# A change to a kernel

A Trainium2 kernel in raw Bass. Each change is traced through the code before it is run; then its result is given, and at the end why.

## The inputs

The reference program's inputs, by name, type and shape:

~~~text
L0_attn_x: float32 [4, 512, 256]
L0_attn_W_K: float32 [16, 128, 256]
L0_attn_W_Q: float32 [16, 128, 256]
L0_attn_W_V: float32 [16, 128, 256]
L0_attn_W_O: float32 [256, 2048]
L0_ffn_weight: float32 [256, 256]
L0_ffn_bias: float32 [256]
L1_attn_in_proj_w: float32 [256, 8512]
L1_attn_conv_w: float32 [4352, 4]
L1_attn_conv_b: float32 [4352]
L1_attn_dt_bias: float32 [64]
L1_attn_A_log: float32 [64]
L1_attn_D_param: float32 [64]
L1_attn_norm_w: float32 [4096]
L1_attn_out_proj_w: float32 [4096, 256]
L1_ffn_gate_w: float32 [704, 256]
L1_ffn_up_w: float32 [704, 256]
L1_ffn_down_w: float32 [256, 704]
L1_ffn_gate_s: float32 [704]
L1_ffn_up_s: float32 [704]
L1_ffn_down_s: float32 [256]
~~~

## The kernel

This version passes the check below. Parts that the changes do not touch are left out, as marked.

~~~python
from contextlib import ExitStack
import concourse.bass as bass
from concourse import mybir
F32 = mybir.dt.float32
BF16 = mybir.dt.bfloat16
F32R = mybir.dt.float32r
ALU = mybir.AluOpType
ACT = mybir.ActivationFunctionType
AX_X = mybir.AxisListType.X
P = 128
EPS = 1e-5
TAPS = 4
def two_layers(nc, x, wqkv, wo_t, w0, b0, w_pair, w_out, w_bc, w_dt, conv_par, dt_bias, a_log,
               d_col, norm_col, gate_t, up_t, down_t, gate_s, up_s, down_s, out):
    NB, S, D = x.shape
    NH = wqkv.shape[0]
    NT = S // P
    KT = D // P
    NPAIR = w_pair.shape[0]
# ... lines 20 to 30 left out
    with ExitStack() as ctx:
# ... lines 32 to 35 left out
        bank = [ctx.enter_context(nc.psum_tensor(f"bank{i}", [P, 512], F32)) for i in range(3)]
# ... lines 37 to 43 left out
        after = sb("after", [P, P])
# ... lines 45 to 47 left out
        w0_sb = sb("w0_sb", [P, KT, D])
        w0_abs = sb("w0_abs", [P, KT])
        w0_sign = sb("w0_sign", [P, KT, D])
        w0_t = sb("w0_t", [P, KT, D])
        b0_bc = sb("b0_bc", [P, D])
        wbc_sb = sb("wbc_sb", [P, KT, 2 * P])
        wdt_sb = sb("wdt_sb", [P, KT, MH])
# ... lines 55 to 59 left out
        gu_r = sb("gu_r", [P, 2, KT, F], F32R)
# ... lines 61 to 66 left out
        xn_t = sb("xn_t", [P, KT, W])
# ... lines 68 to 72 left out
        raw = sb("raw", [P, 2, 3 * KT * P])
        w_r = sb("w_r", [P, 2, 2, 3, KT, P], F32R)
# ... lines 75 to 77 left out
        xn_r = sb("xn_r", [P, 2, KT, W], F32R)
# ... lines 79 to 104 left out
        xn_next_at = ((KT * F, 8 * W + KT * F), (9 * W + KT * F, 8 * W))
        def xn_next(i, k):
            return place_r[:, xn_next_at[i][k]:xn_next_at[i][k] + W]
        gu_low = [place_r[:, at:at + KT * F].rearrange("p (k f) -> p k f", k=KT) for at in (0, 8 * W)]
        gu_raw = place[:, 5 * W:5 * W + 2 * KT * F].rearrange("p (m k f) -> p m k f", m=2, k=KT)
# ... lines 110 to 150 left out
        s_q_done = sem("q_done")
        s_v_done = sem("v_done")
        s_k_done = sem("k_done")
        s_q_ev = sem("q_ev")
        s_k_ev = sem("k_ev")
        s_v_ev = sem("v_ev")
# ... lines 157 to 183 left out
        s_taps_done = sem("taps_done")
# ... lines 185 to 274 left out
        gu_kept = nc.dram_tensor("gu_kept", [2, P, KT * F], F32, kind="Internal").ap()
        out_split = nc.dram_tensor("out_split", [NPAIR, P, D], F32, kind="Internal").ap()
        def first(b):
            return isinstance(b, int) and b == 0
# ... lines 279 to 292 left out
        DVE_CREDITS = ((s_k_ev, 1), (s_v_ev, 1), (s_pt_a, 1), (s_pt_b, 1), (s_z_ev, 1), (s_x2_done, 1), (s_gate_ready, 1),
# ... lines 294 to 305 left out
        def _(sp):
# ... lines 307 to 348 left out
            def next_heads(b, par):
                sp.wait_ge(s_w_used, b * NPAIR + NPAIR - 1 + par)
                if par == 1:
                    sp.wait_ge(s_xn_lo, (b * 2 + 3) * KT)
                    for i in range(2):
                        for k in range(KT):
                            sp.dma_start(xn_r[:, i, k, :].bitcast(F32), xn_next(i, k).bitcast(F32)).then_inc(s_xn_copied, 16)
# ... lines 356 to 365 left out
            def grow_load(b, n, par):
                if not first(b) or not isinstance(n, int) or n > 0:
# ... lines 368 to 389 left out
            def first_sequence():
                with sp.Fori(1, NH // 2) as i:
# ... lines 392 to 408 left out
                def pair(n, par, after, ahead, deep, begin=False):
                    if ahead:
                        spread_load(0, n + 2, par)
                    if not begin:
# ... lines 413 to 420 left out
                for n in range(2):
                    pair(n, n, True, True, True, begin=True)
                with sp.Fori(1, NPAIR // 2 - 2) as i:
# ... lines 424 to 435 left out
            def sequence(b, last):
                with sp.Fori(1, NH // 2) as i:
                    for par in range(2):
                        sp.wait_ge(s_k_done, b * NH + i * 2 + par - 1)
# ... lines 440 to 450 left out
                if not last:
# ... lines 452 to 457 left out
                with sp.Fori(0, NPAIR // 2 - 1) as i:
# ... lines 459 to 464 left out
                for par in range(2):
                    if not last:
# ... lines 467 to 474 left out
            for dst, src in early:
                sp.dma_start(dst, src).then_inc(s_loads, 16)
            for dst, src in late:
                sp.dma_start(dst, src).then_inc(s_late, 16)
# ... lines 479 to 484 left out
        def _(pool):
# ... lines 486 to 540 left out
            def normalised(b, begin=False):
                rstd_of(b * 3, 0, NT)
                if not begin:
                    x_bias(b)
            def x_bias(b):
                if first(b):
# ... lines 547 to 553 left out
            def sequence(b, last):
                if first(b):
                    with pool.Fori(1, NH // 2) as i:
# ... lines 557 to 564 left out
                for d in range(KT):
                    pool.tensor_tensor(xn_r[:, 1, d, 0:W - P], xn_t[:, d, 0:W - P], xn_r[:, 0, d, 0:W - P].bitcast(F32), ALU.subtract)
                pool.wait_ge(s_xn_hi, b * 2 + 2)
                for d in range(KT):
                    pool.tensor_tensor(xn_r[:, 1, d, W - P:W], xn_t[:, d, W - P:W], xn_r[:, 0, d, W - P:W].bitcast(F32),
                                       ALU.subtract).then_inc(s_xn_lo, 1)
                if first(b):
                    split_low(NH, 0, 2 * D)
                    split_low(NH + 1, 1, 2 * D)
                if not last:
                    normalised(b + 1)
                    xn_low(b * 2 + 2, xn_next(1, 0), xn_next(0, 0), 0)
                    pool.wait_ge(s_ffn_up, (b + 1) * FT)
                    if first(b):
                        pool.wait_ge(s_gu_saved, 32)
                    xn_low(b * 2 + 2, xn_next(1, 1), xn_next(0, 1), 1)
                def pair(n, par, ahead, before=1):
# ... lines 582 to 585 left out
                    if ahead and first(b):
# ... lines 587 to 589 left out
                if first(b):
# ... lines 591 to 596 left out
                with pool.Fori(1, NPAIR // 2 - 2) as i:
# ... lines 598 to 604 left out
                if not last:
# ... lines 606 to 608 left out
            normalised(0, begin=True)
# ... lines 610 to 618 left out
        def _(pe):
# ... lines 620 to 635 left out
            def turn_norm(g, tiles, banks):
                pe.wait_ge(s_ln_xn, g + 1)
                for d in range(KT):
# ... lines 639 to 641 left out
            def xn_now(i, k):
                return xn_r[:, i, k, :]
            def project(o, par, m, lows=None, src=xn_now):
                for k in range(KT):
                    if lows is not None:
                        pe.wait_ge(s_xn_lo, lows + k + 1)
                    ins = mm3(o, lambda i: w_r[:, par, i, m, k, :], lambda i: src(i, k), k == 0, k == KT - 1)
                return ins
            def w_wait(b, slot, par):
                if first(b):
                    pe.wait_ge(s_w_ready, slot + 3)
                else:
                    pe.wait_ge(w_fetched[par], ((b - 1) * SLOTS + slot - par + 2) * 8)
            def project_qk(b, h, par, lows=None, src=xn_now):
                N = b * NH + h
                w_wait(b, h, par)
                pe.wait_ge(s_v_ev, N + 1 - par)
                project(bank[0][:], par, 0, lows, src).then_inc(s_q_done, 1)
                pe.wait_ge(s_k_ev, N + 1)
                project(bank[1][:], par, 1, src=src).then_inc(s_k_done, 1)
            def project_v(b, j, par, bk):
                if first(b):
                    pe.wait_ge(s_w_ready, j + 4 - par)
                else:
                    for half in range(2):
                        pe.wait_ge(v_fetched[half], ((b - 1) * NH + j - par + 2) * 8)
                pe.wait_ge(s_q_ev, b * NH + j + 1)
                for x in range(NT // 2):
                    t = par * (NT // 2) + x
                    for k in range(KT):
                        ins = mm3(bank[bk][:, x * D:(x + 1) * D].rearrange("p (a e) -> p a e", a=2),
                                  lambda i: xn_r[:, i, k, t * P:(t + 1) * P], lambda i: w_r[:, :, i, 2, k, :], k == 0, k == KT - 1)
                ins.then_inc(s_v_done, 1)
            def score(b, h, par):
# ... lines 676 to 679 left out
                mm3_late(bank[2][:], lambda i: q_r[:, i, 3 * P:4 * P], lambda i: k_r[:, i, :], s_k_ev, N + 2).then_inc(s_scores_done, 1)
# ... lines 681 to 684 left out
            def turn_probs(b, h, par):
                N = b * NH + h
                pe.wait_ge(s_norm_done, N + 1)
                if not first(b):
                    pe.wait_ge(s_ms_ready, b)
                pe.wait_ge(s_pt_a, N + 1)
                if par == 0:
                    pe.wait_ge(s_v_ev, N + 2)
# ... lines 693 to 706 left out
            def weigh_values(b, h, par):
# ... lines 708 to 711 left out
                pe.wait_ge(s_v_ev, N + 3 - par)
# ... lines 713 to 721 left out
            def turn_w0():
                pe.wait_ge(s_setup_dve, 3)
                for o in range(KT):
                    for k in range(KT):
# ... lines 726 to 728 left out
            def attention_out(b):
                for t, begun in ((2, 0), (0, NH - 2), (1, NH - 2), (3, 0)):
# ... lines 731 to 737 left out
                    if first(b) and t == 2:
                        turn_w0()
                    for k in range(KT):
                        ins = mm(bank[t][:, 0:D], lhsT=xn_t[:, k, t * P:(t + 1) * P], rhs=w0_t[:, k, :],
                                 start=False, stop=(k == KT - 1))
                    ins.then_inc(s_attn_out, 1)
            def ffn_hidden(b, f):
                m = P if f < FT - 1 else FR
                pe.wait_ge(s_ffn_hid, b * FT + f + 1)
                for g, done in ((0, s_ffn_gate), (1, s_ffn_up)):
                    o = bank[FFN_BANKS[f % 2][g]][0:m, :]
                    for k in range(KT):
                        ins = mm3(o, lambda i: (gu_low[g][:, k, f * P:f * P + m] if i else gu_r[:, g, k, f * P:f * P + m]),
                                  lambda i: xn_r[:, i, k, :], k == 0, k == KT - 1)
# ... lines 752 to 764 left out
            def mamba_start(b, last):
                def steps(tiles):
                    for t in tiles:
                        for k in range(KT):
                            ins = mm(bank[2][:, t * MH:(t + 1) * MH], lhsT=xn_t[:, k, t * P:(t + 1) * P], rhs=wdt_sb[:, k, :],
                                     start=(k == 0), stop=(k == KT - 1))
                    return ins
                def b_or_c(i, t0, t1):
                    for k in range(KT):
                        ins = mm(bank[i][:, t0 * P:t1 * P], lhsT=wbc_sb[:, k, i * P:(i + 1) * P], rhs=xn_t[:, k, t0 * P:t1 * P],
                                 start=(k == 0), stop=(k == KT - 1))
# ... lines 776 to 788 left out
                pe.wait_ge(s_xn_lo, (b * 2 + 2) * KT)
                if first(b):
# ... lines 791 to 801 left out
                             start=True, stop=True)
                ins.then_inc(s_cum_done, 1)
                ffn_hidden(b, 2)
                pe.wait_ge(s_conv_silu, b * (NPAIR + 2) + 2)
                for t in range(NT):
                    ins = pe.transpose(bank[0][:, t * P:(t + 1) * P], b_t[:, t * P:(t + 1) * P], ident[:])
                ins.then_inc(s_b_turned, 1)
                pe.wait_ge(s_conv_silu, b * (NPAIR + 2) + 3)
                for t in range(NT):
                    ins = mm(bank[1][:, t * P:(t + 1) * P], lhsT=b_t[:, t * P:(t + 1) * P], rhs=c_t[:, t * P:(t + 1) * P],
                             start=True, stop=True)
                ins.then_inc(s_cb_done, 1)
                pe.wait_ge(s_cum_ev, b + 1)
                for t in range(NT):
                    ins = pe.transpose(bank[6][:, t * P:(t + 1) * P], neg_cum[:, t * P:(t + 1) * P], ident[:])
                ins.then_inc(s_cum_turned, 1)
                ffn_hidden(b, 3)
                pe.wait_ge(s_cb_ev, b + 1)
                project_x(b, 0, 0)
                ffn_hidden(b, 4)
                pe.wait_ge(s_cum_t_ready, b + 1)
                pe.wait_ge(s_b_ev, b + 1)
                if not last:
                    turn_norm(b * 3 + 3, range(NT), (6, 0)).then_inc(s_ln_turned, 1)
                ffn_hidden(b, 5)
                if not last:
                    pe.wait_ge(s_ln_xnt, b * 2 + 3)
                project_gate(b, 0, 0)
                project_x(b, 1, 1)
                if not last:
                    pe.wait_ge(s_xnt_half, b * 2 + 3)
                pe.wait_ge(s_dec_ready, b + 1)
                ffn_down(b)
            def project_x(b, n, par):
                N = b * NPAIR + n
                w_wait(b, NH + n, par)
                pe.wait_ge(s_taps_done, N + b * 2 + 2)
                project(bank[1][:], par, 1).then_inc(s_xc_done, 1)
            def project_gate(b, n, par):
                pe.wait_ge(s_gate_ready, b * NPAIR + n + 1)
                project(bank[0][:], par, 0).then_inc(s_w_used, 1)
            def turn_x(b, n, par):
                N = b * NPAIR + n
                pe.wait_ge(s_conv_silu, N + b * 2 + 4)
                for t in range(NT):
                    ins = pe.transpose(bank[2][:, t * P:(t + 1) * P], xs[:, par, t * P:(t + 1) * P], ident[:])
                ins.then_inc(s_x_turned, 1)
            def make_states(b, n, par):
                N = b * NPAIR + n
                pe.wait_ge(s_xw_ready, N + 1)
                pe.wait_ge(s_state_ev, N + 1)
                for c in range(NT - 1):
                    ins = mm(bank[2][:, c * P:(c + 1) * P], lhsT=b_sb[:, c, :], rhs=x_w[:, c, :], start=True, stop=True)
                ins.then_inc(s_state_done, 1)
            def off_block(b, n, par):
                N = b * NPAIR + n
                pe.wait_ge(s_carried, (N + 1) * 4)
                pe.wait_ge(s_c_grow, N + 1)
                for c in range(1, NT):
                    for h in range(2):
                        ins = mm(bank[5][h * HD:(h + 1) * HD, c * P:(c + 1) * P], lhsT=state[:, c - 1, h * HD:(h + 1) * HD],
                                 rhs=c_grow[:, par, h, (c - 1) * P:c * P], start=False, stop=True, skip_group_check=True)
                ins.then_inc(s_off_done, 1)
            def in_block(b, n, par):
                N = b * NPAIR + n
                pe.wait_ge(s_mix_ready, N + 2)
                pe.wait_ge(s_xdt_ready, N + 2)
                pe.wait_ge(s_hid_ready, N + 1)
                for c in range(NT):
                    for h in range(2):
                        ins = mm(bank[5][h * HD:(h + 1) * HD, c * P:(c + 1) * P], lhsT=x_dt[:, par, c, h * HD:(h + 1) * HD],
                                 rhs=mix[:, par, h, c * P:(c + 1) * P], start=(c == 0), stop=(c == 0), skip_group_check=True)
            def project_out(b, n, par, begin, last):
                N = b * NPAIR + n
                pe.wait_ge(s_hid_ready, N + 2)
                if first(b):
                    pe.wait_ge(s_out_ready, n + 3)
                else:
                    pe.wait_ge(out_fetched[par], (N - NPAIR - par + 2) * 8)
                for t in range(NT):
# ... lines 882 to 902 stand in the diff
                pe.wait_ge(s_late, 16 * N_LATE)
                pe.wait_ge(s_v_ev, (b + 1) * NH + 1)
                pe.wait_ge(s_z_ev, (b + 1) * NH - 1)
                out_heads(0, range(NH - 2))
                turn_probs(b, NH - 1, 1)
                pe.wait_ge(s_k_ev, (b + 1) * NH + 1)
                out_heads(1, range(NH - 2))
                weigh_values(b, NH - 1, 1)
                attention_out(b)
                mamba_start(b, last)
                def pair(n, par, more, ahead, before=2):
                    if more:
# ... lines 915 to 924 stand in the diff
                        pe.wait_ge(s_res_ready, b + 1)
                    if before > 0:
                        project_out(b, n - 1, 1 - par, isinstance(n, int) and n == 1, False)
                    in_block(b, n, par)
                    off_block(b, n, par)
                    if more:
                        make_states(b, n + 1, 1 - par)
                make_states(b, 0, 0)
                pair(0, 0, True, True, before=0)
                pair(1, 1, True, True, before=1)
                with pe.Fori(1, NPAIR // 2 - 1) as i:
                    for par in range(2):
                        pair(i * 2 + par, par, True, True)
                pair(NPAIR - 2, 0, True, False)
                pair(NPAIR - 1, 1, False, False)
                if not last:
                    pe.wait_ge(s_xn_copied, (b + 1) * 64)
                    project_v(b + 1, 0, 0, 0)
                if not last:
                    pe.wait_ge(s_state_ev, (b + 1) * NPAIR + 1)
                    score(b + 1, 0, 0)
                    pe.wait_ge(s_v_ev, (b + 1) * NH + 2)
                project_out(b, NPAIR - 1, 1, False, True)
                pe.wait_ge(s_summed, (b + 1) * (NPAIR + 1) - (1 if last else 0))
                pe.wait_ge(s_hid_ready, (b + 1) * NPAIR + 1)
                if last:
                    pe.wait_ge(s_squared, (b + 1) * NPAIR + 1)
                for t in range(NT):
                    ins = mm(bank[5][:, t:t + 1], lhsT=sumsq[:, t * P:(t + 1) * P], rhs=ones[:, 0:1], start=True, stop=not last)
                    if last:
                        ins = mm(bank[5][:, t:t + 1], lhsT=square[:, t * P:(t + 1) * P], rhs=ones[:, 0:1], start=False, stop=True)
                ins.then_inc(s_ss_done, 1)
# ... lines 957 to 963 stand in the diff
            sequence(0, False)
            for b in range(1, NB - 1):
                sequence(b, False)
            sequence(NB - 1, True)
        @block.scalar
        def _(act):
            for free, n in ACT_CREDITS:
                act.sem_inc(free, n)
            A = act.activation
            def copy_out(dst, src, done):
                A(dst, src, ACT.Copy).then_inc(done, 1)
            def high_out(dst, src, ready, count, done):
                act.wait_ge(ready, count)
                A(dst, src, ACT.Copy).then_inc(done, 1)
            def qk_high(b, h, copied=None):
                N = b * NH + h
                act.wait_ge(s_q_done, N + 1)
                A(q_r[:, 0, :], bank[0][:], ACT.Copy, scale=SCALE).then_inc(s_q_hi, 1)
                if copied is not None:
                    act.wait_ge(s_xn_copied, copied)
                high_out(k_r[:, 0, :], bank[1][:], s_k_done, N + 1, s_k_hi)
            def v_high(b, j, par, bk):
                high_out(v_r[:, :, 0, par * 2:par * 2 + 2, :], v_half(bk), s_v_done, b * NH + j + 1, s_v_hi)
            def w_high(slot, par, width):
                act.wait_ge(w_in[par], (slot - par + 2) * 8)
                if not isinstance(slot, int) or slot > 1:
                    act.wait_ge(w_saved[par], (slot - par) * 8)
                A(w_r_flat[par][0][:, 0:width], raw[:, par, 0:width], ACT.Copy).then_inc(s_w_hi, 1)
            def exps(b, h, par):
                N = b * NH + h
                for j, (q, bk, at) in enumerate(((3, 2, 0), (2, 3, 0), (0, 3, 384), (1, 4, 0))):
                    w = (q + 1) * P
                    act.wait_ge(s_max_done, N * NT + (j + 1 if bk != 3 else 3))
                    ins = A(prob[:, par, P_AT[q]:P_AT[q] + w], bank[bk][:, at:at + w], ACT.Exp,
                            bias=neg_max[:, par, q:q + 1], accum_out=total[:, par, q:q + 1])
                ins.then_inc(s_exp_done, 1)
            def probs_high(b, h):
                N = b * NH + h
                act.wait_ge(s_z_done, N + 1)
                high_out(prob_r[:, 0, 0:512], bank[5][:], s_turned_a, N + 1, s_pt_a_hi)
                high_out(prob_r[:, 0, 512:1024], bank[6][:], s_turned_b, N + 1, s_pt_b_hi)
                high_out(prob_r[:, 0, 1024:NP], bank[7][:, 0:256], s_turned_c, N + 1, s_pt_c_hi)
            def xn_high(k):
                act.wait_ge(s_ln_xnt, k + 1)
                act.wait_ge(s_xnt_half, k + 1)
                A(xn_r[:, 0, :, :], xn_t[:], ACT.Copy).then_inc(s_xn_hi, 1)
            def xn_next_high(k):
                act.wait_ge(s_ln_xnt, k + 1)
                act.wait_ge(s_xnt_half, k + 1)
                for d in range(KT):
                    ins = A(xn_next(0, d), xn_t[:, d, :], ACT.Copy)
                ins.then_inc(s_xn_hi, 1)
            def gu_split(m):
                A(gu_r[:, m, :, :], gu_raw[:, m, :, :], ACT.Copy).then_inc(s_gu_high, 1)
            def out_high(n, par):
                act.wait_ge(out_in[par], (n - par + 2) * 8)
                act.wait_ge(s_projected, n + 1)
                if not isinstance(n, int) or n > 1:
                    act.wait_ge(out_saved[par], (n - par) * 8)
                A(wo_n[:, par, :], raw_out[:, par, :], ACT.Copy, scale=norm_sb[:, bass.ds(n, 1)]).then_inc(s_out_ready, 1)
            def squares(b, n):
                N = b * NPAIR + n
                act.wait_ge(s_hid_ready, N + 2)
                act.wait_ge(s_summed, N + b + 1)
                if isinstance(n, int) and n == 0:
                    act.wait_ge(s_grow_saved, b * 16 + 16)
                A(square, hid, ACT.Square).then_inc(s_squared, 1)
            def gate_tanh(b, n, par):
                N = b * NPAIR + n
                act.wait_ge(s_w_used, b * NPAIR + n + 1)
                act.wait_ge(s_gate_ready, N + 1)
                A(gate_th[:], bank[0][:], ACT.Tanh, scale=0.5).then_inc(s_gate_tanh, 1)
            def tap_now(k, ch, src):
                act.wait_ge(s_conv_silu, k + 1)
                A(conv_acc[:], src, ACT.Identity, bias=conv_sb[:, ch, TAPS:TAPS + 1],
                  scale=conv_sb[:, ch, TAPS - 1:TAPS]).then_inc(s_tap0, 1)
            def conv_tanh(k, over):
                act.wait_ge(s_taps_done, k + 1)
                A(over[:], conv_acc[:], ACT.Tanh).then_inc(s_conv_tanh, 1)
            def pair_conv_start(b, n):
# ... lines 1044 to 1053 left out
            def sequence(b, last):
                def head(h, par, more, ahead):
                    if more:
                        qk_high(b, h + 1)
                    probs_high(b, h)
                    if par == 0:
                        v_high(b, h + 1, 1, 0)
                    if ahead and first(b):
                        act.wait_ge(s_v_done, b * NH + h + 2 - par)
                        w_high(h + 2, par, 3 * D)
                    if more:
                        exps(b, h + 1, 1 - par)
                        if par == 1:
                            v_high(b, h + 1, 0, 5)
                with act.Fori(0, NH // 2 - 1) as i:
                    for par in range(2):
                        head(i * 2 + par, par, True, True)
                head(NH - 2, 0, True, False)
                head(NH - 1, 1, False, False)
                if first(b):
# ... lines 1074 to 1076 left out
                if first(b):
# ... lines 1078 to 1089 left out
                if first(b):
# ... lines 1091 to 1110 left out
                if first(b):
# ... lines 1112 to 1119 left out
                if not last:
# ... lines 1121 to 1124 left out
                if not last:
# ... lines 1126 to 1141 left out
                if first(b):
# ... lines 1143 to 1148 left out
                def pair(n, par, more, ahead, deep, begin=False):
# ... lines 1150 to 1153 left out
                    if more:
                        act.wait_ge(s_state_ev, N + 2)
                        conv_tanh(K + n + 3, bank[2])
                    if not begin:
                        squares(b, n - 1)
                    if more:
                        gate_tanh(b, n + 1, 1 - par)
                        if deep and first(b):
# ... lines 1162 to 1167 left out
                    elif not last:
                        if first(b):
                            act.wait_ge(s_gu_saved, 32)
                        qk_high(b + 1, 0, copied=(b + 1) * 64)
                    if first(b):
                        out_high(n, par)
                pair(0, 0, True, True, True, begin=True)
                pair(1, 1, True, True, True)
                with act.Fori(1, NPAIR // 2 - 2) as i:
# ... lines 1177 to 1182 left out
                if not last:
                    v_high(b + 1, 0, 0, 0)
                squares(b, NPAIR - 1)
                if not last:
# ... lines 1187 to 1199 left out
        def _(dve):
# ... lines 1201 to 1205 left out
            def low_of(dst, src, high, ready, count, done):
                dve.wait_ge(ready, count)
                tt(dst, src, high.bitcast(F32), ALU.subtract).then_inc(done, 1)
            def ln_stats(g, src, tiles):
                for t in tiles:
                    ins = dve.bn_stats(stats[:, t, :], src[:, t, :])
# ... lines 1212 to 1220 left out
            def ln_apply(g, src, tiles):
                dve.wait_ge(s_ln_rstd, g + 1)
                for t in tiles:
                    ins = ts(xn[:, t, :], src[:, t, :], meanvar[:, t, 0:1], rstd[:, t:t + 1], ALU.subtract, ALU.mult)
# ... lines 1225 to 1228 left out
            def qk_low(b, h):
# ... lines 1230 to 1232 left out
                low_of(k_r[:, 1, :], bank[1][:], k_r[:, 0, :], s_k_hi, N + 1, s_k_ev)
            def v_low(b, j, par, bk):
                low_of(v_r[:, :, 1, par * 2:par * 2 + 2, :], v_half(bk), v_r[:, :, 0, par * 2:par * 2 + 2, :],
                       s_v_hi, b * NH + j + 1, s_v_ev)
# ... lines 1237 to 1274 left out
            def conv_tap(k, ch, src, back):
                dve.wait_ge((s_tap0, s_tap1, s_tap2)[back - 1], k + 1)
                stt(out=conv_acc[:, back:W], in0=src[:, 0:W - back], scalar=conv_sb[:, ch, TAPS - 1 - back:TAPS - back],
                    in1=conv_acc[:, back:W], op0=ALU.mult, op1=ALU.add).then_inc((s_tap1, s_tap2, s_taps_done)[back - 1], 1)
            def conv_taps(k, ch, src):
                for back in range(1, TAPS):
                    conv_tap(k, ch, src, back)
# ... lines 1282 to 1308 left out
            def setup():
# ... lines 1310 to 1316 left out
                for o in range(KT):
# ... lines 1318 to 1330 left out
            def sequence(b, last):
                def head(h, par, more):
                    N = b * NH + h
                    if more:
                        qk_low(b, h + 1)
                    probs_low(b, h)
                    if par == 0:
                        v_low(b, h + 1, 1, 0)
                    if more:
                        maxima(b, h + 1, 1 - par)
                    dve.wait_ge(s_z_done, N + 2)
                    dst = z_t[:, h, :] if isinstance(h, int) else z_t[:, bass.ds(h, 1), :].rearrange("p h w -> p (h w)")
                    dve.tensor_copy(dst, bank[7][:]).then_inc(s_z_ev, 1)
                    if more:
                        normalise(b, h + 1, 1 - par)
                        if par == 1:
                            v_low(b, h + 1, 0, 5)
                with dve.Fori(0, NH // 2 - 1) as i:
                    for par in range(2):
                        head(i * 2 + par, par, True)
                head(NH - 2, 0, True)
                head(NH - 1, 1, False)
                if first(b):
                    setup()
                dve.wait_ge(s_late, 16 * N_LATE)
                if first(b):
# ... lines 1357 to 1399 left out
                if not last:
# ... lines 1401 to 1404 left out
                if not last:
# ... lines 1406 to 1408 left out
                if not last:
# ... lines 1410 to 1433 left out
                def pair(n, par, more, ahead, begin=False):
                    if not begin:
# ... lines 1436 to 1438 left out
                    if more:
                        conv_end(K + n + 3, xs[:, 1 - par, :], bank[2])
                    mixed(b, n, par)
                    if more:
# ... lines 1443 to 1446 left out
                    elif not last:
                        qk_low(b + 1, 0)
                pair(0, 0, True, True, begin=True)
                pair(1, 1, True, True)
                with dve.Fori(1, NPAIR // 2 - 1) as i:
# ... lines 1452 to 1457 left out
                if not last:
# ... lines 1459 to 1462 left out
                if not last:
# ... lines 1464 to 1476 left out
            for k in range(KT):
# ... lines 1478 to 1486 left out
def kernel(**inputs):
# ... lines 1488 to 1493 left out
    NH, DH, D = a["L0_attn_W_Q"].shape
# ... lines 1495 to 1540 left out
~~~

## The check

Each version is built for the chip and then run in the instruction-level simulator with its race detector on. The run must end, and the outputs must be finite and agree with the reference within bounds. A version can fail by a data race, a semaphore race, a deadlock, NaN or inf, wrong values, a read of memory that it has not written, or a refusal by the build. The simulator fills memory that was never written with NaN and refuses most reads of bytes that still belong to an earlier tile.

## Change 1, to the kernel above

~~~diff
--- before.py
+++ after.py
@@ -882,21 +882,30 @@
                     ins = mm(out_tile((6, 7), t), lhsT=hid[:, t * P:(t + 1) * P], rhs=wo_n[:, par, :],
                              start=begin and t % 2 == 0, stop=last, skip_group_check=True)
                 ins.then_inc(s_projected, 1)
-            def first_qk(b):
-                project_qk(b, 0, 0, lows=b * 2 * KT, src=xn_now if first(b) else xn_next)
+            def first_q(b):
+                pe.wait_ge(s_v_ev, b * NH + 1)
+                project(bank[0][:], 0, 0, src=xn_next).then_inc(s_q_done, 1)
+            def first_k(b):
+                w_wait(b, 0, 0)
+                pe.wait_ge(s_k_ev, b * NH + 1)
+                project(bank[1][:], 0, 1, b * 2 * KT, xn_next).then_inc(s_k_done, 1)
             def sequence(b, last):
-                def head(h, par, more):
+                def head(h, par, more, begin=False):
                     if more:
                         project_qk(b, h + 1, 1 - par)
+                    if begin:
+                        project_v(b, h + 1, 1, 0)
                     turn_probs(b, h, par)
-                    if par == 0:
+                    if par == 0 and not begin:
                         project_v(b, h + 1, 1, 0)
                     if more:
                         score(b, h + 1, 1 - par)
                     weigh_values(b, h, par)
                     if more and par == 1:
                         project_v(b, h + 1, 0, 5)
-                with pe.Fori(0, NH // 2 - 1) as i:
+                for h in range(2):
+                    head(h, h, True, begin=first(b) and h == 0)
+                with pe.Fori(1, NH // 2 - 1) as i:
                     for par in range(2):
                         head(i * 2 + par, par, True)
                 head(NH - 2, 0, True)
@@ -915,10 +924,12 @@
                         project_gate(b, n + 1, 1 - par)
                     elif not last:
                         pe.wait_ge(s_gate_ready, (b + 1) * NPAIR + 1)
-                        pe.wait_ge(s_taps_done, (b + 1) * (NPAIR + 2))
-                        first_qk(b + 1)
+                        first_q(b + 1)
                     if ahead:
                         project_x(b, n + 2, par)
+                    elif more and not last:
+                        pe.wait_ge(s_taps_done, (b + 1) * (NPAIR + 2) + 1)
+                        first_k(b + 1)
                     if more:
                         turn_x(b, n + 1, 1 - par)
                     if before == 1:
@@ -957,7 +968,7 @@
             keep_busy(11)
             turn_norm(0, range(NT), (6, 7)).then_inc(s_ln_turned, 1)
             keep_busy(8)
-            first_qk(0)
+            project_qk(0, 0, 0, lows=0)
             project_v(0, 0, 0, 0)
             score(0, 0, 0)
             pe.wait_ge(s_v_ev, 2)
~~~

### Trace

1. The diff, hunk by hunk.
 - `first_qk` is split. `first_q(b)` waits on `s_v_ev`, writes `bank[0]`, increments `s_q_done` and reads `w_r` par 0 matrix 0 and `xn_next`. `first_k(b)` has `w_wait(b, 0, 0)`, waits on `s_k_ev` and the `s_xn_lo` counts, writes `bank[1]` and increments `s_k_done`.
 - The attention `head` gains `begin`. For head 0 of the first sequence, `project_v(b, 1, 1, 0)` is issued ahead of `turn_probs(b, 0, 0)`.
 - The head loop is peeled: h = 0 and 1 in Python, then `pe.Fori(1, NH // 2 - 1)`.
 - In `pair`, the `not last` branch of the last pair loses its `s_taps_done` wait and calls `first_q(b + 1)`. The pair with `more` but not `ahead` gains `pe.wait_ge(s_taps_done, (b + 1) * (NPAIR + 2) + 1)` and `first_k(b + 1)`.
 - The opening call becomes `project_qk(0, 0, 0, lows=0)`, with `src` at its default `xn_now`.

2. Opening call. The old `first_qk(0)` gave `lows=b * 2 * KT` = 0 and `src=xn_now`. The new call gives the same two values, so the instructions are identical.

3. Peeled loop. The old `Fori(0, NH // 2 - 1)` covered heads 0 to NH-3. The new form covers 0 and 1, then i from 1, so heads 2 to NH-3. `head(1, 1, True, begin=False)` still does `project_v(b, 2, 0, 5)` through `more and par == 1`. Coverage is unchanged.

4. Does the earlier V projection of head 0 wait for something that now comes after it? PE order is now qk(1), v(1), turn_probs(0). `project_v` with j = 1, par = 1 waits `s_w_ready` for 1 + 4 - 1 = 4. `project_qk(0, 1, 1)` just before it waits slot + 3 = 4, so that wait is already met. It also waits `s_q_ev` for 2, which is the evacuation of head 1's Q. ACT's `head(0)` starts with `qk_high(b, 1)` and DVE's with `qk_low(b, 1)`, both ahead of `probs_high(b, 0)` and `probs_low(b, 0)`. Neither needs the turned probabilities, so no cycle forms.

5. Is `bank[0]` or a weight slot harmed by that move? `bank[0]` held Q of head 1, and the `s_q_ev` count of 2 covers its last reader. ACT's `w_high(h + 2, par, 3 * D)` waits `s_v_done` at h + 2 - par, which is 2 for h = 0. PE issues qk(0), v(0), qk(1), v(1), and MATMULs complete in program order, as the Trainium skill's TensorE page states. A count of 2 therefore still follows every read of par 0. For h = 1 the count is again 2, and qk(1) and v(1) are both done. `turn_probs(0)` waits `s_v_ev` for 2, which the credit plus v(0) supplies. The reordering holds.

6. Which pair takes the new `elif more and not last` branch? `pair(0)`, `pair(1)` and the Fori have `ahead` True. `pair(NPAIR - 1, 1, False, False)` has `more` False. Only `pair(NPAIR - 2, 0, True, False)` takes it. `sequence(0, False)` runs first with `last` False, so the branch executes at b = 0 with the wait `s_taps_done >= (NPAIR + 2) + 1` = NPAIR + 3.

7. What does `s_taps_done` count? `conv_tap(k, ch, src, back)` increments `(s_tap1, s_tap2, s_taps_done)[back - 1]`, so one increment comes per convolution, at back = 3. `conv_tanh(k, over)` waits `s_taps_done` for k + 1 before reading `conv_acc`. Pair n ends convolution `K + n + 3` for channel pair n + 1, so pair m has index K + m + 2, and indices K and K + 1 are B and C. PE's wait agrees: `turn_x` waits `s_conv_silu` for N + b*2 + 4 and B's reader waits for b*(NPAIR+2)+2, giving K = b*(NPAIR+2) with one credit on `s_conv_silu`.

8. Is there a starting credit on `s_taps_done` that would make NPAIR + 3 reachable? Part of `DVE_CREDITS` is left out. The printed uses settle it. With one credit, `conv_tanh(k)` could pass its k + 1 when only k convolutions are complete and read `conv_acc` while the taps of k are still writing. Likewise `project_x(b, n)` waits N + b*2 + 2, which without a credit is exactly the end of convolution n - 1 (index K + n + 1), the previous user of `bank[1]`. With a credit it would overwrite `bank[1]` under the taps. The passing code thus fixes the credit at zero.

9. Run the counts at b = 0. After B and C the value is 2. After pair 0 it is 3, and after a middle pair m it is m + 3. After the last pair, NPAIR - 1, it is NPAIR + 2. The removed wait asked for (0 + 1)*(NPAIR + 2) = NPAIR + 2, the full count of one sequence. Extending `project_x`'s formula to n = NPAIR gives NPAIR + 2 too. The new wait asks for one more.

10. Who can supply increment NPAIR + 3? It is convolution index NPAIR + 2, the B convolution of sequence 1. Its taps wait `s_tap0` and work on the output of `b_or_c`, which PE issues inside `mamba_start(1, last)`. That call is in `sequence(1, ...)`, after the whole attention of sequence 1 and later on the same PE stream than the blocked wait. PE cannot pass its own wait to get there.

11. Do the other engines free it otherwise? PE stopped in `pair(NPAIR - 2)` has not issued `turn_x(b, NPAIR - 1, 1)` or this pair's `in_block`, `off_block` and `make_states`. ACT and DVE finish what they can and then wait on PE counts such as `s_state_done`, `s_x_turned` or `s_off_done`. No printed path raises `s_taps_done` past NPAIR + 2 meanwhile. The wait can never be met, on any schedule.

12. Remaining places, briefly. `first_q` has no `w_wait`, but `first_k` is earlier on PE and carries `w_wait(b, 0, 0)`, so slot 0 would already be fetched. SP's `next_heads` at par 0 waits `s_w_used` for b*NPAIR + NPAIR - 1, which the gate projection of pair NPAIR - 2 supplied before this point, so the fetch itself adds no block. The `xn_next` low halves are guarded by `lows` in `first_k`. `first_q` comes after it.

13. Weighing. The attention reordering and the peeled loop close through `s_q_ev`, `s_v_done` and `s_w_ready`. The split of Q and K adds one wait whose target exceeds all increments available before it by exactly one. It is certain, it falls in sequence 0, and no fault was found ahead of it. The forecast is a deadlock with PE held at the `s_taps_done` wait before `first_k(1)`.

Verdict before the run: it deadlocks (chance of passing: 3 in 100).

### Result

The version deadlocked.

~~~text
DeadlockException: Deadlock detected!
simulate(): machine quiescent with 7 timeline(s) still parked — deadlock:
  Core 0: DVE waits for PE, PE waits for DVE.
  The program has branches, so an instruction said to be still to come may never run.
  Core 0: DVE is stuck at I-9133 (TensorTensor, kernel.py:1313): x_turned (Sem170) is 31 and must be >= 32. PE I-2859 (Matmult, kernel.py:847) would add 1, but comes 11 instructions after I-2846, where PE is stuck; 18 more instructions would add to it.
  Core 0: PE is stuck at I-2846 (EventSemaphore, just before kernel.py:625): taps_done (Sem154) is 34 and must be >= 35. DVE I-9404 (TensorScalarPtr, kernel.py:1288) would add 1, but comes 140 instructions after I-9133, where DVE is stuck; 23 more instructions would add to it.
  Core 0: PL is stuck at I-1077 (EventSemaphore, just before kernel.py:516): xdt_ready (Sem171) is 32 and must be >= 33. DVE I-9133 (TensorTensor, kernel.py:1313) would add 1, but DVE is stuck at it; 18 more instructions would add to it.
  Core 0: ACT is stuck at I-6898 (EventSemaphore, just before kernel.py:985): state_done (Sem173) is 32 and must be >= 33. PE I-2889 (Matmult, kernel.py:854) would add 1, but comes 36 instructions after I-2846, where PE is stuck; 18 more instructions would add to it.
  Core 0: SP is stuck at I-322 (DMACopy, kernel.py:339): out_ready (Sem207) is 33 and must be >= 34. ACT I-6912 (Activation, kernel.py:1034) would add 1, but comes 9 instructions after I-6898, where ACT is stuck.
~~~

## Trying a fix

Steps 9 to 11 found it: PE holds `taps_done` at 34, all of NPAIR + 2, and needs 35 before `first_k(1)`. The added `+ 1` is the fault. K's early completion also no longer implies Q's, so SP's `s_k_done` reload gate needs `s_q_done` beside it.

~~~diff
--- before.py
+++ after.py
@@ -438,4 +438,5 @@
                     for par in range(2):
                         sp.wait_ge(s_k_done, b * NH + i * 2 + par - 1)
+                        sp.wait_ge(s_q_done, b * NH + i * 2 + par - 1)
                         qk_fetch(i * 2 + par, par)
                     sp.wait_ge(s_v_done, b * NH + i * 2)
@@ -929,5 +930,5 @@
                         project_x(b, n + 2, par)
                     elif more and not last:
-                        pe.wait_ge(s_taps_done, (b + 1) * (NPAIR + 2) + 1)
+                        pe.wait_ge(s_taps_done, (b + 1) * (NPAIR + 2))
                         first_k(b + 1)
                     if more:
~~~

The last convolution of a sequence brings the count to 34 and frees `bank[1]`, so PE now passes. ACT still waits for Q before writing K, and SP now waits for both before reloading. The risk is SP's left-out order in later sequences: if the fetch for `w_wait` follows an output load that needs a projection after `first_k`, another deadlock appears. Passing is still more likely. Chance of passing: 74 in 100.

The patched version passed the check.

The run confirms that PE gets past the `s_taps_done` wait at NPAIR + 2 and that the later sequences end; the patched version was not run on a chip. The patch cures the fault, and Q and K stay split. The added `s_q_done` wait was not tested alone. That SP "needs" it, and that it gates a "reload", is a guess at left-out lines. The printed PE code shows that only head 0 of a later sequence now issues K before Q; for the other heads the added wait orders nothing new.

## Why change 1 failed

The rule comes from the code: a wait may not exceed the increments that can occur before it. Before the change, `first_qk` stood in the last pair and waited for NPAIR + 2, the full count of one sequence. That count also said that the taps had finished with `bank[1]`. A chip would hang as well (not run); the Trainium skill's page on debugging hangs names unsatisfiable semaphore waits as a cause.

The trace in hindsight. Steps 6, 7, 9 and 10 decided it, and they hold. Step 9 holds when its pairs are read as channel pairs: 3 after channel pair 0 and m + 3 after m.

Step 8 inferred a zero credit on `s_taps_done` although part of `DVE_CREDITS` is left out; the value at the stop agrees with it. Step 11's view of who waits is borne out for DVE and ACT.

The reordered head 0 of steps 4 and 5 is settled for the simulator, since the patched version keeps it. Step 12's claim that the fetch adds no block rests partly on left-out SP lines; the pass bears it out for the patched version.

To carry over. When a semaphore wait is moved or its count is changed, check that no increment it needs depends, directly or through other engines, on work the waiting engine issues after the wait.
